# A change to a kernel

A Trainium2 kernel in raw Bass. Each change is traced through the code before it is run; then its result is given, and at the end why.

## The inputs

From the reference program:

~~~python
kernel_name = 'mk_decoder_postln_d2_seqx_r8_53abc7'
~~~

The reference program's inputs, by name, type and shape:

~~~text
x: float32 [32, 64, 256]
ctx_2048: float32 [32, 64, 256]
L0_attn_Wq: float32 [256, 256]
L0_attn_Wk: float32 [256, 256]
L0_attn_Wv: float32 [256, 256]
L0_attn_Wo: float32 [256, 256]
L0_attn_gamma: float32 [16]
L0_attn_beta: float32 [16]
L0_xattn_q_w: float32 [256, 256]
L0_xattn_q_b: float32 [256]
L0_xattn_k_w: float32 [256, 256]
L0_xattn_k_b: float32 [256]
L0_xattn_v_w: float32 [256, 256]
L0_xattn_v_b: float32 [256]
L0_xattn_k_img_w: float32 [256, 256]
L0_xattn_k_img_b: float32 [256]
L0_xattn_v_img_w: float32 [256, 256]
L0_xattn_v_img_b: float32 [256]
L0_xattn_o_w: float32 [256, 256]
L0_xattn_o_b: float32 [256]
L0_xattn_norm_q_w: float32 [256]
L0_xattn_norm_k_w: float32 [256]
L0_xattn_norm_k_img_w: float32 [256]
L0_ffn_Wg: float32 [16, 256]
L0_ffn_W1: float32 [16, 176, 256]
L0_ffn_W3: float32 [16, 176, 256]
L0_ffn_W2: float32 [16, 256, 176]
L0_ffn_Ws1: float32 [352, 256]
L0_ffn_Ws3: float32 [352, 256]
L0_ffn_Ws2: float32 [256, 352]
L1_attn_Wq: float32 [256, 256]
L1_attn_Wk: float32 [256, 64]
L1_attn_Wv: float32 [256, 64]
L1_attn_Wo: float32 [256, 256]
L1_xattn_Wq: float32 [256, 256]
L1_xattn_Wk: float32 [256, 256]
L1_xattn_Wv: float32 [256, 256]
L1_ffn_rw1: float32 [256, 128]
L1_ffn_rw2: float32 [128, 8]
L1_ffn_w1: float32 [8, 256, 1024]
L1_ffn_b1: float32 [8, 1024]
L1_ffn_w2: float32 [8, 1024, 256]
L1_ffn_b2: float32 [8, 256]
~~~

## The kernel

This version passes the check below. Parts that the changes do not touch are left out, as marked.

~~~python
import concourse.bass as bass
from concourse import mybir
from contextlib import ExitStack
import numpy as np
import itertools
F32 = mybir.dt.float32
BF16 = mybir.dt.bfloat16
U32 = mybir.dt.uint32
ACT = mybir.ActivationFunctionType
ALU = mybir.AluOpType
AX = mybir.AxisListType.X
BATCH, SEQ, DIM = 32, 64, 256
# ... lines 13 to 29 left out
HS, SC = SHARED * I0, 3
# ... lines 31 to 48 left out
class Count:
    def __init__(self, es, nc, name, per=1, step=1, counted=None):
# ... lines 51 to 53 left out
        self.total = PAIRS * per * step
# ... lines 55 to 67 left out
        engine = self.uses[i][1]
# ... lines 69 to 79 left out
def busy(nc, bank, block, n, blocks=4):
    dst = bank[:, 0:blocks * P].rearrange("p (c k) -> p c k", k=P)
    for _ in range(n):
        nc.tensor.matmul(dst, block, block.unsqueeze(1).broadcast_to([P, blocks, P]), start=True, stop=True)
PAIRS = TILES // 2
PTOK = 2 * P
RG = 4
def pair_tiles(p):
    return slice(2 * p, 2 * p + 2)
def row_scores(nc, S, still, moving, pair_in_group):
    for t in range(2):
        for m in range(KC):
            for r in range(RG):
                rows = slice(32 * r, 32 * r + 32)
                at = (2 * t + m) * P
                for s in range(PER):
                    seq = (2 * pair_in_group + t) * PER + s
                    last = nc.tensor.matmul(S[r][s * SEQ:(s + 1) * SEQ, at:at + P],
                                            still(rows, m, t, s), moving(rows, m, seq), start=True, stop=True)
    return last
def layer0(nc, es, io, fx):
    PJ, SB, OB = fx.PJ, fx.SB, fx.OB
    X, XTA = fx.X, fx.XT
    ROUNDS = PAIRS + 2
    def inputs_of(g):
        return {name: [(name, g, i) for i in range(n)] for name, n in
                (("la_q", 2), ("la_k", 2), ("la_var", 1), ("la_v", 2), ("xa_k", 2), ("xa_ks", 1), ("xa_kb", 1),
                 ("xa_v", 2))}
    fill = {(i, s): [] for i in range(-1, ROUNDS) for s in range(4)}
    for g in range(GROUPS):
        n, i = inputs_of(g), 2 * (g - 1)
        if g == 0:
            fill[-1, 0] += n["la_q"] + n["la_k"] + n["la_var"] + n["la_v"]
            fill[0, 0] += n["xa_k"]
            fill[0, 1] += n["xa_ks"]
            fill[0, 2] += n["xa_kb"]
            fill[0, 3] += n["xa_v"]
        else:
            fill[i, 0] += n["la_q"]
            fill[i, 1] += n["la_k"]
            fill[i, 2] += n["la_var"]
            fill[i + 1, 0] += n["la_v"]
            fill[i + 1, 1] += n["xa_k"]
            fill[i + 1, 2] += n["xa_ks"]
# ... lines 124 to 138 stand in the diff
        return 16 * (p // 2 + 1 + (p % 2 == 0))
    emptier = {"kv": "A", "up": "A", "la_q": "A", "la_k": "A", "la_var": "D", "la_v": "D", "xa_k": "A", "xa_ks": "D", "xa_kb": "A",
               "xa_v": "D", "la_otr": "A", "la_out": "D", "xa_xtr": "A", "xa_q": "A", "xa_qs": "D", "xa_otr": "A",
               "xa_out": "D", "r_xtr": "A", "r_logit": "D"}
    def la(i):
        return i < PAIRS
    def xa(i):
        return 0 <= i - 1 < PAIRS
    def router(i):
        return 0 <= i - 2 < PAIRS
    uses = list(fill[-1, 0])
    for i in range(ROUNDS):
        uses += fill[i, 0]
        uses += [("r_xtr", i - 2)] * router(i)
        uses += fill[i, 1]
        uses += [("la_otr", i)] * la(i)
        uses += [("r_logit", i - 2)] * router(i)
        uses += [("la_out", i)] * la(i)
        uses += fill[i, 2]
        uses += fill[i, 3]
        uses += [("xa_xtr", i)] * la(i)
        uses += [("xa_otr", i - 1)] * xa(i)
        uses += [("xa_q", i)] * la(i)
        uses += [("xa_out", i - 1)] * xa(i)
        uses += [("xa_qs", i)] * la(i)
    pj = Banks(es, nc, "l0_pj_", PJ, [(u, emptier[u[0]]) for u in uses])
    def sem(name):
        return es.enter_context(nc.semaphore("l0_" + name))
    def count(name, per=1, step=1):
        return Count(es, nc, "l0_" + name, per, step)
    idle = sem("idle")
    fold, folded, zeroed, ld_w, ld_n = sem("fold"), sem("folded"), sem("zeroed"), sem("ld_w"), sem("ld_n")
    ld_x, ld_xt, ld_c = (count(n, step=16) for n in ("ld_x", "ld_xt", "ld_c"))
    ls_full, xs_full, pt_full = count("ls_full"), count("xs_full"), count("pt_full", RG)
    ls_used, xs_used, pt_used = count("ls_used", RG), count("xs_used", RG), count("pt_used", RG)
    lw_ready, xw_ready = count("lw_ready", RG), count("xw_ready", RG)
    lo_full, lo_done, xo_full, xo_done = (count(n, 2) for n in ("lo_full", "lo_done", "xo_full", "xo_done"))
    fx.first_counts = {"pt_full": pt_full, "pt_used": pt_used, "lo_full": lo_full, "lo_done": lo_done,
                       "xo_full": xo_full, "xo_done": xo_done}
    ln1_done, ln2_done = count("ln1_done", 2), count("ln2_done", 2)
    ln1_stats, ln2_stats, ln1_root, ln2_root = (count(n) for n in ("ln1_stats", "ln2_stats", "ln1_root", "ln2_root"))
    biased, q_root, k_root, kx_full = count("biased"), count("q_root"), count("k_root"), count("kx_full")
    WLOADS, NLOADS = 4 * 16, 13 * 16
    with ExitStack() as mem:
        def sb(name, shape):
# ... lines 184 to 201 left out
        XT = sb("XT", [P, KC, PTOK])
# ... lines 203 to 211 left out
        with nc.Block() as block:
            @block.sync
            def _(sp):
# ... lines 215 to 253 left out
                for name, g, n in [use for i in range(-1, ROUNDS) for s in range(4) for use in fill[i, s]]:
                    use = name, g, n
                    if name == "kv":
                        pj.wait_emptied(sp, use)
                        sp.dma_start(fx.kv[g * P:(g + 1) * P, :], kv_staged(g)).then_inc(fx.kv_kept[g % 2], 16)
                        if g % 2 and g // 2 + 2 < PAIRS:
# ... lines 260 to 280 left out
            def _(pool):
# ... lines 282 to 296 left out
                    root(rs[:, n], mv[:, n, :, 1], EPS_LN, done)
                def keys(g):
                    pj.wait_emptied(pool, ("xa_kb", g, 0))
                    own(pool, nc.gpsimd.tensor_tensor(KR, KR, RKB[:].unsqueeze(1).broadcast_to([P, KC, GTOK]),
                                                      ALU.mult))
                    for m in range(KC):
                        for a in range(2):
                            last = nc.gpsimd.tensor_scalar(
                                KX[:, g % 2, m, :, a, :], KR[:, m, :].rearrange("p (s k) -> p s k", s=GSEQ),
                                parn[:, m, a:a + 1], 1.0, ALU.mult, ALU.mult)
                    last.then_inc(kx_full.sem, 1)
                pool.wait_ge(fx.ready, fx.READY)
                pool.wait_ge(ld_n, NLOADS)
                pool.wait_ge(folded, 5)
                for i in range(ROUNDS):
                    if i == PAIRS - 2:
                        pj.wait_full(pool, ("xa_v", GROUPS - 1, 1))
                        nc.gpsimd.memset(fx.S13[:, :, :, HS:], 0.0)
                        nc.gpsimd.memset(fx.S2[:, SC - 1, :], 0.0).then_inc(fx.padded, 1)
                    if la(i):
                        norm_root(i, 0, ln1_stats, ln1_root)
                    for s in range(4):
                        for name, g, _ in fill[i, s]:
                            if name == "xa_ks":
                                pj.wait_emptied(pool, (name, g, 0))
                                nc.gpsimd.tensor_tensor(ks[:], ks[:], fx.neghalf[:, 0:1].broadcast_to([P, TG]),
                                                        ALU.pow).then_inc(k_root.sem, 1)
                            elif name == "xa_kb":
                                keys(g)
                    if la(i):
                        pj.wait_full(pool, ("xa_xtr", i))
                        nc.gpsimd.tensor_tensor(X[:, pair_tiles(i), :], X[:, pair_tiles(i), :],
                                                ob[:].unsqueeze(1).broadcast_to([P, 2, DIM]),
                                                ALU.add).then_inc(biased.sem, 1)
                        pj.wait_emptied(pool, ("xa_qs", i))
                        nc.gpsimd.tensor_tensor(qs[:, i % 2], qs[:, i % 2], fx.neghalf[:, 0:1].broadcast_to([P, 2]),
                                                ALU.pow).then_inc(q_root.sem, 1)
                    if xa(i):
                        norm_root(i - 1, 1, ln2_stats, ln2_root)
            @block.scalar
            def _(act):
                act.wait_ge(fx.ready, fx.READY)
                act.wait_ge(folded, 5)
                act.wait_ge(zeroed, 3)
# ... lines 341 to 347 stand in the diff
                            if g >= 2:
                                act.wait_ge(fx.kv_kept[g % 2], 16 * (g // 2))
                            if g == KV_EARLY:
                                pj.wait_full(act, ("xa_ks", GROUPS - 1, 0))
                            nc.scalar.activation(kv_staged(g), pj.bank(use)[:], ACT.Copy).then_inc(pj.emptied["A"], 1)
                        elif name == "up":
                            pj.wait_full(act, use)
                            if (g, m) == (0, 0):
                                pj.wait_emptied(act, ("la_var", GROUPS - 1, 0))
                                act.wait_ge(kx_full.sem, kx_full.at(GROUPS - 1))
                            nc.scalar.activation(fx.raw[:, m * SC + g, :], pj.bank(use)[:], ACT.Copy).then_inc(
                                pj.emptied["A"], 1)
                        elif name == "la_q":
                            pj.wait_full(act, use)
                            nc.scalar.activation(SQ[:, m, :], pj.bank(use)[:], ACT.Square, bias=cbp[:, 2:3])
                            for a in range(2):
                                last = nc.scalar.activation(
                                    QM[:, g % 2, m, :, a, :], pj.bank(use)[:].rearrange("p (s q) -> p s q", s=GSEQ),
                                    ACT.Identity, bias=cbp[:, a:a + 1], scale=par[:, a:a + 1])
                            last.then_inc(pj.emptied["A"], 1)
                        elif name == "la_k":
                            pj.wait_full(act, use)
                            nc.scalar.activation(SQ[:, KC + m, :], pj.bank(use)[:], ACT.Square, bias=cbp[:, 2:3])
                            nc.scalar.activation(KL[:, g % 2, m, :], pj.bank(use)[:], ACT.Identity,
                                                 bias=cbp[:, 2:3]).then_inc(pj.emptied["A"], 1)
                        elif name == "xa_k":
                            pj.wait_full(act, use)
                            if g:
                                act.wait_ge(kx_full.sem, kx_full.at(g - 1))
                            nc.scalar.activation(SQK[:, m, :], pj.bank(use)[:], ACT.Square, bias=cols[:, 1, m:m + 1])
                            nc.scalar.activation(KR[:, m, :], pj.bank(use)[:], ACT.Identity,
                                                 bias=cols[:, 1, m:m + 1]).then_inc(pj.emptied["A"], 1)
                        elif name == "xa_kb":
                            pj.wait_full(act, use)
                            nc.scalar.activation(RKB[:], pj.bank(use)[:], ACT.Copy).then_inc(pj.emptied["A"], 1)
                def turned_pair(use, dst):
                    pj.wait_full(act, use)
                    nc.scalar.activation(dst.rearrange("p m (t q) -> p t m q", t=2),
                                         pj.bank(use)[:].rearrange("p (t m q) -> p t m q", t=2, m=KC),
                                         ACT.Copy).then_inc(pj.emptied["A"], 1)
                def exps(j, which):
                    act.wait_ge(q_root.sem, q_root.at(j))
                    for r in which:
                        act.wait_ge(xs_used.sem, xs_used.at(j, r))
# ... lines 392 to 436 left out
            def _(dve):
# ... lines 438 to 460 left out
                def inputs(i, s):
                    for use in fill[i, s]:
# ... lines 463 to 584 left out
            def _(pe):
# ... lines 586 to 601 left out
                for v in range(4):
                    for m in range(KC):
                        at = (2 * v + m) * SEQ
                        last = nc.tensor.transpose(OB[1][:, at:at + SEQ], vecs[0:SEQ, v, m * P:(m + 1) * P],
                                                   fx.ident[0:SEQ, 0:SEQ])
# ... lines 607 to 627 left out
                def values(use):
                    _, g, n = use
                    for t in range(2):
                        last = product(nc, pj.bank(use)[:, t * DIM:(t + 1) * DIM], chunks(XTIN, 2 * n + t),
                                       [wv[:, m, :] for m in range(KC)])
                    return last
                def variance_steps(g, step):
                    pj.wait_emptied(pe, ("la_k", g, 1))
                    pj.before_fill(pe, ("la_var", g, 0))
                    for t in range(TG):
                        step(t)
                        last = variances(g, t)
                        if t == 1:
                            pj.before_fill(pe, among[g])
                            (values if g == 0 else keys_and_values)(among[g])
                    last.then_inc(pj.full, 2)
                def inputs(i, s):
                    for use in fill[i, s]:
                        name, g, n = use
                        if use in among.values():
# ... lines 648 to 667 left out
                        elif name == "la_v":
                            last = values(use)
# ... lines 670 to 674 left out
                        elif name == "xa_ks":
                            pj.wait_emptied(pe, ("xa_k", g, 1))
                            for t in range(TG):
                                last = product(nc, bank[:, t:t + 1], chunks(SQK, t), [fx.ones[:, 0:1]] * KC)
                        elif name == "xa_kb":
                            pe.wait_ge(k_root.sem, k_root.at(g))
                            for t in range(TG):
                                last = nc.tensor.matmul(bank[:, t * P:(t + 1) * P], ks[:, t:t + 1].broadcast_to([P, P]),
                                                        fx.ident[:], start=True, stop=True)
# ... lines 684 to 694 left out
                def turn_pair(use, src):
                    pj.before_fill(pe, use)
                    for c in range(4):
                        last = nc.tensor.transpose(pj.bank(use)[:, c * P:(c + 1) * P], src[:, c // 2, c % 2 * P:(c % 2 + 1) * P],
                                                   fx.ident[:])
# ... lines 700 to 707 left out
                for i in range(ROUNDS):
# ... lines 709 to 759 left out
                    def turn_weights(r):
                        pe.wait_ge(xw_ready.sem, xw_ready.at(j, r))
                        for c in range(4):
                            last = nc.tensor.transpose(SB[r][:, c * P:(c + 1) * P], WX[:, r, c * P:(c + 1) * P],
                                                       fx.ident[:])
                        last.then_inc(pt_full.sem, 1)
                    beside = xa(i) and any(u[0] == "la_var" for u in fill[i, 2])
                    if beside:
                        front, (_, g_next, _), _ = fill[i, 2]
                        pj.before_fill(pe, front)
                        keys_and_values(front).then_inc(pj.full, 1)
# ... lines 771 to 807 left out
                    if la(i):
# ... lines 809 to 811 left out
                        for t in range(2):
                            last = product(nc, pj.bank(use)[:, t:t + 1], chunks(SQQ, t), [fx.ones[:, 0:1]] * KC)
                        last.then_inc(pj.full, 1)
I32 = mybir.dt.int32
class Route:
# ... lines 817 to 833 left out
        self.need, self.key, self.exp, self.rank, self.after = (sb(n, [P, 1]) for n in
                                                                ("need", "key", "exp", "rank", "after"))
# ... lines 836 to 849 left out
    def on_pe(self, nc, pe, before, ones, rank_bank, total_bank):
# ... lines 851 to 854 left out
        nc.tensor.matmul(total_bank[:, 0:n], ones[:], flat, start=True, stop=True).then_inc(self.counted, 1)
# ... lines 856 to 935 left out
    def order_on_dve(self, nc, dve, slot_no, ident, tile_row, key_bank, table_bank, fill=None, fills=((), ())):
# ... lines 937 to 953 left out
        do(dve, v.tensor_scalar(self.diag[:], ident, self.key[:, 0:1], None, ALU.mult))
# ... lines 955 to 958 left out
        for i in fills[0]:
            fill(i)
# ... lines 961 to 967 left out
        for i in fills[1]:
            fill(i)
        dve.wait_ge(self.counted, 3)
        v.tensor_copy(self.table[:].rearrange("p i n -> p (i n)"), table_bank[:, 0:3 * n]).then_inc(self.placed, 1)
    def order_on_pe(self, nc, pe, ones, key_bank, table_bank, between=None):
        pe.wait_ge(self.steps.sem, self.key_step)
        nc.tensor.matmul(key_bank[:, 0:P], ones[:], self.diag[:], start=True, stop=True).then_inc(self.counted, 1)
        if between:
            between()
        pe.wait_ge(self.steps.sem, self.table_step)
        nc.tensor.matmul(table_bank[:, 0:3 * self.slot_tiles], ones[:], self.vals[:].rearrange("p i n -> p (i n)"),
                         start=True, stop=True).then_inc(self.counted, 1)
    def ready_on_dve(self, nc, dve, ident, req_bank, ready_bank, ahead, fill=None, fills=((), ())):
# ... lines 981 to 994 left out
        for i in fills[0]:
            fill(i)
        dve.wait_ge(self.counted, 4)
        do(dve, v.tensor_reduce(self.last[0:TILES, :], req_bank[0:TILES, 0:P], AX, ALU.max))
        do(dve, v.tensor_scalar(self.diag[0:TILES, 0:TILES], ident[0:TILES, 0:TILES], self.last[0:TILES, 0:1], None,
                                ALU.mult))
        self.ready_step = do.k
        for i in fills[1]:
            fill(i)
        dve.wait_ge(self.counted, 5)
        v.tensor_copy(self.ready[:], ready_bank[:, 0:TILES]).then_inc(self.placed, 1)
    def ready_on_pe(self, nc, pe, ones, ident, req_bank, ready_bank, between=None):
        pe.wait_ge(self.steps.sem, self.req_step)
        nc.tensor.transpose(req_bank[0:TILES, 0:P], self.req[:], ident[:]).then_inc(self.counted, 1)
        if between:
            between()
        pe.wait_ge(self.steps.sem, self.ready_step)
        nc.tensor.matmul(ready_bank[:, 0:TILES], ones[0:TILES, :], self.diag[0:TILES, 0:TILES],
                         start=True, stop=True).then_inc(self.counted, 1)
PEEL = 7
def tile_pipeline(engine, step, n, visits=(), done=0):
# ... lines 1016 to 1034 left out
def add_rows(nc, pool, fx, t, own, fetch=None):
    rows, x = fx.GA[:, t % 2 * (t < EARLY)], fx.X[:, t, :]
    for k in range(TOP0):
        if fetch:
            fetch(k)
        last = nc.gpsimd.tensor_scalar(rows[:, k], rows[:, k], fx.wt0[:, t, k:k + 1], 1.0, ALU.mult, ALU.mult)
    own(pool, last)
    own(pool, nc.gpsimd.tensor_tensor(rows[:, 0:2], rows[:, 0:2], rows[:, 2:4], ALU.add))
    own(pool, nc.gpsimd.tensor_tensor(x, x, rows[:, 0], ALU.add))
    own(pool, nc.gpsimd.tensor_tensor(x, x, rows[:, 1], ALU.add))
class SecondLayer:
    NORMED = 2
    def __init__(self, es, nc, mem):
        sb = lambda n, shape: mem.enter_context(nc.sbuf_tensor("l1_" + n, shape, F32))
        self.wq, self.wk, self.wv = sb("wq", [P, KC, DIM]), sb("wk", [P, KC, DIM]), sb("wv", [P, KC, SEQ])
        self.wo, self.xwq = sb("wo", [P, KC, DIM]), sb("xwq", [P, KC, DIM])
        self.rw1, self.rw2 = sb("rw1", [P, KC, P]), sb("rw2", [P, E1])
        n = 2 * self.NORMED
        self.st, self.mv, self.rs = sb("st0", [P, n, 6]), sb("mv0", [P, n, 2]), sb("rs0", [P, n])
        self.ld_n = es.enter_context(nc.semaphore("l1_ld_n"))
        self.whole, self.stats, self.root = (es.enter_context(nc.semaphore("l1_first_" + n)) for n in (
            "whole", "stats", "root"))
    def load_weights(self, sp, io):
        for dst, src in ((self.wq, io["sa_wq"]), (self.wk, io["sa_wk"]), (self.wv, io["sa_wv"]), (self.wo, io["sa_wo"]),
                         (self.xwq, io["xb_wq"]), (self.rw1, io["rw1"])):
            sp.dma_start(dst[:], src.rearrange("(m p) o -> p m o", p=P)).then_inc(self.ld_n, 16)
        sp.dma_start(self.rw2[:], io["rw2"]).then_inc(self.ld_n, 16)
    def moments_on_dve(self, nc, dve, X, own):
        dve.wait_ge(self.whole, 1)
        for t in range(2 * self.NORMED):
            last = nc.vector.bn_stats(self.st[:, t, :], X[:, t, :])
        own(dve, last)
        for t in range(2 * self.NORMED):
            last = nc.vector.bn_aggr(self.mv[:, t, :], self.st[:, t, :])
        last.then_inc(self.stats, 1)
    def root_on_pool(self, nc, pool, neghalf, own):
        n = 2 * self.NORMED
        pool.wait_ge(self.stats, 1)
        own(pool, nc.gpsimd.tensor_scalar(self.rs[:], self.mv[:, :, 1], EPS_LN, None, ALU.add))
        nc.gpsimd.tensor_tensor(self.rs[:], self.rs[:], neghalf[:, 0:1].broadcast_to([P, n]), ALU.pow).then_inc(self.root, 1)
    def apply_on_dve(self, nc, dve, X):
        dve.wait_ge(self.root, 1)
        for t in range(2 * self.NORMED):
            nc.vector.tensor_scalar(X[:, t, :], X[:, t, :], self.mv[:, t, 0:1], self.rs[:, t:t + 1], ALU.subtract, ALU.mult)
# ... lines 1079 to 1085 stand in the diff
            return mem.enter_context(nc.sbuf_tensor("m0_" + name, shape, dt))
        def sem(name):
            return es.enter_context(nc.semaphore("m0_" + name))
        r = Route(es, nc, mem, (fx.pos0, fx.wt0), "r0_", E0, TOP0, NGRP, NT, fx.dve_steps)
        W13 = sb("W13", [P, KC, E0, IW])
        W2A, W2B = sb("W2A", [P, E0, DIM]), sb("W2B", [P, E0, DIM])
        S13, S2 = fx.S13, fx.S2
        GS, US, HS_T = (sb("GS", [P, 2, GTOK]), sb("US", [P, 2, GTOK]),
                        fx.raw[:].rearrange("p (g c) t -> p g c t", g=2))
        Z = sb("Z", [P, TILES, DIM])
        XG, XGT = GS[:].rearrange("p a (b d) -> p (a b) d", d=DIM), sb("XGT", [P, 2, KC * P])
        SG, H, HT = sb("SG", [P, 2, I0]), sb("H", [P, 2, I0]), fx.HT
        Y = US[:, 0, :].rearrange("p (b d) -> p b d", d=DIM)
        BT, BH, BU, BY = fx.PJ, fx.SB[0:2], fx.SB[2:4], fx.OB
        ld_sh, ld_w, padded = fx.ld_sh, sem("ld_w"), fx.padded
        sh_full, sh_used, sh_h = sem("sh_full"), sem("sh_used"), sem("sh_h")
        z_full, z_used = sem("z_full"), sem("z_used")
        sent, in_place, z_added = [sem(f"sent{b}") for b in range(2)], sem("in_place"), sem("z_added")
        slots, rows_out = (x.rearrange("(s p) d -> p s d", p=P) for x in (fx.xs, fx.ys))
        ld_x = [sem(f"ld_x{b}") for b in range(4)]
        t_full, t_used = sem("t_full"), sem("t_used")
        u_full, gate, h_done = sem("u_full"), sem("gate"), sem("h_done")
        ht_full, ht_used = sem("ht_full"), sem("ht_used")
        y_full, y_used = sem("y_full"), sem("y_used")
        stored = [sem(f"stored{b}") for b in range(2)]
        due, gathered = sem("due"), [sem(f"gathered{b}") for b in range(2)]
        with nc.Block() as block:
            @block.sync
            def _(sp):
                for b in range(2):
                    sp.sem_inc(stored[b], 16)
                sp.wait_ge(fx.slots_zeroed, 32)
                for m in range(KC):
                    sp.dma_start(W13[:, m], io["w13"][m, :, 0:E0, :]).then_inc(ld_w, 16)
                sp.dma_start(W2A[:], io["w2"][0:P, 0:E0, :]).then_inc(ld_w, 16)
                sp.wait_ge(padded, 2)
                sp.dma_start(W2B[0:KI], io["w2"][P:I0, 0:E0, :]).then_inc(ld_w, 16)
                sp.wait_ge(r.placed, 2)
                def load(j, b, checked=None):
                    if checked is not None:
                        need = sp.value_load(r.tneed[0:1, bass.ds(checked, 1)], min_val=1, max_val=TILES)
                    s = sp.value_load(r.tslot[0:1, bass.ds(j, 1)], min_val=0, max_val=NT - 1)
                    sp.wait_ge(t_full, j + 1)
                    if checked is not None:
# ... lines 1130 to 1152 left out
            def _(pool):
                nc.gpsimd.memset(HT, 0.0)
                nc.gpsimd.memset(W2B[:], 0.0).then_inc(padded, 1)
                for c in range(SC):
# ... lines 1157 to 1159 left out
                for n in range(SC, POOL_GATES):
                    g, c = divmod(n, SC)
# ... lines 1162 to 1210 left out
            def _(act):
                act.wait_ge(padded, 2)
                for c in range(SC):
                    nc.scalar.activation(HS_T[:, 0, c, :], HS_T[:, 0, c, :], ACT.Silu).then_inc(sh_used, 2)
                for g in range(GROUPS):
                    for c in range(SC if g else 0):
                        n = SC * g + c
                        act.wait_ge(sh_full, 2 * (n - SC) + 1)
                        if n >= SC + 2:
                            act.wait_ge(sh_h, n - 1)
                        nc.scalar.activation(GS[:, n % 2, :], BT[0][:], ACT.Silu).then_inc(sh_used, 1)
                        act.wait_ge(sh_full, 2 * (n - SC) + 2)
# ... lines 1223 to 1229 left out
                for p in range(PAIRS - 2, PAIRS):
# ... lines 1231 to 1236 left out
                def silu(j, b):
                    act.wait_ge(u_full, j + 1)
                    nc.scalar.activation(SG[:, b % 2, :], BU[b % 2][:, 0:I0], ACT.Silu).then_inc(gate, 1)
# ... lines 1240 to 1244 left out
                    s = act.value_load(r.tslot[0:1, bass.ds(j, 1)], min_val=0, max_val=NT - 1)
                    act.wait_ge(y_used, j + 1)
                    act.dma_start(rows_out[:, bass.ds(s, 1), :], Y[:, b % 2, :].unsqueeze(1)).then_inc(stored[b % 2], 16)
                def step(j, b, ahead):
                    if follows(ahead, 3):
                        rows(j + 3, b + 3)
                    if follows(ahead, 2):
                        silu(j + 2, b + 2)
                    if follows(ahead, 1):
                        turned_product(j + 1, b + 1)
                    store(j, b)
                def load(j, b):
                    need = act.value_load(r.tneed[0:1, j:j + 1], min_val=1, max_val=TILES)
                    s = act.value_load(r.tslot[0:1, j:j + 1], min_val=0, max_val=NT - 1)
                    act.wait_ge(t_full, j + 1)
                    act.wait_ge(in_place, need)
                    act.dma_start(XG[:, b, :].unsqueeze(1), slots[:, bass.ds(s, 1), :]).then_inc(ld_x[b], 16)
                act.wait_ge(sh_h, SC * GROUPS)
                act.wait_ge(r.placed, 2)
                for j in range(4):
                    load(j, j)
                rows(0, 0)
                load(4, 0)
                rows(1, 1)
                load(5, 1)
                silu(0, 0)
                rows(2, 2)
                load(6, 2)
                silu(1, 1)
                turned_product(0, 0)
                tile_pipeline(act, step, NT)
            @block.vector
            def _(dve):
                def slot_numbers():
                    r.steps(dve, nc.vector.tensor_reduce(fx.slot_no[:, 1:2], fx.before[:], AX, ALU.add))
                    r.steps(dve, nc.vector.tensor_scalar(fx.slot_no[:, 0:1], fx.slot_no[:, 1:2], -1.0, float(P - 1),
                                                         ALU.mult, ALU.add))
                    r.steps(dve, nc.vector.tensor_scalar(fx.slot_no[:, 1:2], fx.slot_no[:, 0:1], float(P), 0.0,
                                                         ALU.mult, ALU.add))
                r.on_dve(nc, dve, fx.LG[:], fx.tri[:], fx.last_first[:, 0:E0], fx.thresholds[:], BH[0], BH[1], slot_numbers)
                dve.wait_ge(sh_h, POOL_GATES)
                def gated(n):
                    g, c = divmod(n, SC)
                    dve.wait_ge(sh_used, 2 * n + 2)
                    dve.wait_ge(z_full, 2 * (g - 1))
# ... lines 1290 to 1299 stand in the diff
                                            ALU.mult).then_inc(h_done, 1)
                def step(j, b, ahead):
                    if follows(ahead, 2):
                        product(j + 2, b + 2)
                    dve.wait_ge(y_full, j + 1)
                    dve.wait_ge(stored[b % 2], 8 * (j + (2 - b % 2)))
                    nc.vector.tensor_copy(Y[:, b % 2, :], BY[b % 2][:, 0:DIM]).then_inc(y_used, 1)
                product(0, 0)
                product(1, 1)
                tile_pipeline(dve, step, NT, ((56, lambda: fx.l1.moments_on_dve(nc, dve, fx.X, r.steps)),
                                              (68, lambda: fx.l1.apply_on_dve(nc, dve, fx.X))))
            @block.tensor
            def _(pe):
                pe.sem_inc(t_full, 4)
                def shared_up(g, parts=range(SC)):
                    for c in parts:
                        n = SC * g + c
                        for i in range(2):
                            if n > SC:
                                pe.wait_ge(sh_used, 2 * n - 1 + i)
                            product(nc, BT[i][:], [S13[:, m, i, c * P:(c + 1) * P] for m in range(KC)],
                                    [fx.XT[:, m, g * GTOK:(g + 1) * GTOK] for m in range(KC)]).then_inc(sh_full, 1)
                def shared_down(g):
                    pe.wait_ge(sh_h, SC * (g + 1))
                    for i in range(2):
                        p = 2 * g + i
                        if p >= 2:
                            pe.wait_ge(z_used, p - 1)
                        for t in range(2):
                            tok = slice((2 * i + t) * P, (2 * i + t + 1) * P)
                            last = product(nc, BY[p % 2][:, t * DIM:(t + 1) * DIM],
                                           [HS_T[:, g % 2, c, tok] for c in range(SC)], [S2[:, c, :] for c in range(SC)])
                        last.then_inc(z_full, 1)
                shared_up(1)
                shared_down(0)
# ... lines 1335 to 1344 stand in the diff
                    return pe.value_load(r.texp[0:1, bass.ds(j, 1)], min_val=0, max_val=E0 - 1)
                def rows(j, b):
                    pe.wait_ge(ld_x[b], 4 * (j - b) + 16)
                    for m in range(KC):
                        last = nc.tensor.transpose(BT[b % 2][:, m * P:(m + 1) * P], XG[:, b, m * P:(m + 1) * P],
                                                   fx.ident[:])
                    last.then_inc(t_full, 1)
                def gate_up(j, b):
                    e = expert(j)
                    pe.wait_ge(t_used, j + 1)
                    for m in range(KC):
                        last = nc.tensor.matmul(BU[b % 2][:, 0:IW], XGT[:, b % 2, m * P:(m + 1) * P],
                                                W13[:, m, bass.ds(e, 1), :], start=m == 0, stop=m == KC - 1)
                    last.then_inc(u_full, 1)
                def turn_product(j, b):
                    pe.wait_ge(h_done, j + 1)
                    nc.tensor.transpose(BH[b % 2][:, 0:P], H[:, b % 2, 0:P], fx.ident[:])
                    nc.tensor.transpose(BH[b % 2][0:KI, P:2 * P], H[:, b % 2, P:I0], fx.ident[:]).then_inc(ht_full, 1)
                def step(j, b, ahead):
                    if follows(ahead, 3):
                        rows(j + 3, (b + 3) % 4)
                    if follows(ahead, 2):
                        gate_up(j + 2, b + 2)
                    if follows(ahead, 1):
                        turn_product(j + 1, b + 1)
                    e = expert(j)
                    if not follows(ahead, 2):
                        pe.wait_ge(y_used, j - 1)
                    pe.wait_ge(ht_used, j + 1)
                    nc.tensor.matmul(BY[b % 2][:, 0:DIM], HT[:, b % 2, 0, :], W2A[:, bass.ds(e, 1), :],
                                     start=True, stop=False)
                    nc.tensor.matmul(BY[b % 2][:, 0:DIM], HT[:, b % 2, 1, :], W2B[:, bass.ds(e, 1), :],
                                     start=False, stop=True).then_inc(y_full, 1)
                pe.wait_ge(r.placed, 3)
                pe.wait_ge(ld_w, 64)
                busy(nc, BH[0], fx.ones[:], 4)
                pe.wait_ge(sh_used, 2 * SC * GROUPS)
                pe.wait_ge(z_used, PAIRS)
                rows(0, 0)
                rows(1, 1)
                busy(nc, BH[0], fx.ones[:], 2)
                gate_up(0, 0)
                rows(2, 2)
                gate_up(1, 1)
                turn_product(0, 0)
                tile_pipeline(pe, step, NT)
                busy(nc, BH[0], fx.ones[:], 5)
def layer1(nc, es, io, fx):
    PJ, SB, OB, X = fx.PJ, fx.SB, fx.OB, fx.X
    ROUNDS = range(-1, PAIRS + 2)
    def has(p):
        return 0 <= p < PAIRS
    uses = []
    for i in ROUNDS:
# ... lines 1399 to 1406 left out
        uses += [("r1_logit", 0)] * (i == PAIRS + 1)
# ... lines 1408 to 1417 left out
    def kv_at(p):
        return 16 * (PAIRS // 2 + (p % 2 == 0)) + 32 * (p // 2 + 1)
# ... lines 1420 to 1423 left out
        count(n, fx.first_counts[n].per, counted=fx.first_counts[n]) for n in (
            "pt_full", "pt_used", "lo_full", "lo_done", "xo_full", "xo_done"))
# ... lines 1426 to 1433 left out
    with ExitStack() as mem:
# ... lines 1435 to 1441 left out
        XT = sb("XT", [P, KC, PTOK])
# ... lines 1443 to 1460 left out
        with nc.Block() as block:
            @block.sync
            def _(sp):
# ... lines 1464 to 1471 left out
                for p in range(2, PAIRS):
# ... lines 1473 to 1476 left out
            def _(pool):
# ... lines 1478 to 1501 left out
                for i in ROUNDS:
# ... lines 1503 to 1518 left out
                    if NORMED <= i + 2 < PAIRS:
# ... lines 1520 to 1525 left out
            def _(act):
# ... lines 1527 to 1541 left out
                for i in ROUNDS:
# ... lines 1543 to 1602 left out
                    if i == PAIRS + 1:
                        pj.wait_emptied(act, ("r1_h", PAIRS - 2))
                        for lo in range(0, (PAIRS - 1) * PTOK, GTOK):
                            part = HR[:, lo:min(lo + GTOK, (PAIRS - 1) * PTOK)]
# ... lines 1607 to 1616 left out
                    if has(i - 2):
# ... lines 1618 to 1620 left out
                        if i - 2 < PAIRS - 1:
# ... lines 1622 to 1639 left out
            def _(dve):
# ... lines 1641 to 1645 left out
                nc.vector.tensor_copy(one_hot[:], fx.ident[:]).then_inc(masked, 1)
# ... lines 1647 to 1686 left out
                for i in ROUNDS:
# ... lines 1688 to 1716 left out
                    if NORMED <= i + 2 < PAIRS:
# ... lines 1718 to 1721 left out
                    if NORMED <= i + 2 < PAIRS:
# ... lines 1723 to 1744 left out
            def _(pe):
                pe.wait_ge(first.ld_n, NLOADS)
                pe.wait_ge(masked, 4)
                def turn_pair(use, src):
                    pj.before_fill(pe, use)
                    for c in range(4):
                        last = nc.tensor.transpose(pj.bank(use)[:, c * P:(c + 1) * P],
                                                   src[:, c // 2, c % 2 * P:(c % 2 + 1) * P], fx.ident[:])
# ... lines 1753 to 1774 left out
                for i in ROUNDS:
# ... lines 1776 to 1799 left out
                    if has(j):
                        if last_rounds:
                            busy(nc, SB[0], fx.ones[:], 4)
                        pj.wait_emptied(pe, ("xb_q", j))
                        turn_pair(("xb_qtr", j), QN)
                    if last_rounds:
                        busy(nc, SB[0], fx.ones[:], 1, 2)
                    if has(i - 2):
# ... lines 1808 to 1810 left out
                        for c in range(4):
                            last = nc.tensor.transpose(pj.bank(use)[:, c * P:(c + 1) * P],
                                                       O2[:, c // 2, c % 2 * P:(c % 2 + 1) * P], fx.ident[:])
# ... lines 1814 to 1817 left out
                    if last_rounds:
                        busy(nc, SB[0], fx.ones[:], 1, 2 if has(j) else 4)
                    if has(i - 2):
# ... lines 1821 to 1823 left out
                        for c in range(4):
                            last = nc.tensor.transpose(pj.bank(use)[:, c * P:(c + 1) * P],
                                                       OT2[:, c // 2, c % 2].rearrange("p s q -> p (s q)"), fx.ident[:])
                        last.then_inc(pj.full, 1)
                    if last_rounds:
                        busy(nc, SB[0], fx.ones[:], 1, 2)
# ... lines 1830 to 1834 left out
                    if has(i):
                        for r in range(RG):
                            pe.wait_ge(w_ready.sem, w_ready.at(i, r))
                            for c in range(4):
                                last = nc.tensor.transpose(SB[r][:, c * P:(c + 1) * P], W[:, r, c * P:(c + 1) * P],
                                                           fx.ident[:])
# ... lines 1841 to 1872 left out
                    if i == PAIRS + 1:
# ... lines 1874 to 1880 left out
                    if last_rounds:
                        busy(nc, OB[0], fx.ones[:], 1, 2)
# ... lines 1883 to 1891 left out
                    if last_rounds:
                        busy(nc, OB[0], fx.ones[:], 1, 2)
# ... lines 1894 to 1899 left out
                    if has(j):
                        if last_rounds:
                            busy(nc, OB[0], fx.ones[:], 1, 2)
# ... lines 1903 to 1920 left out
                busy(nc, OB[0], fx.ones[:], 1, 2)
                use = ("r1_logit", 1)
                pj.before_fill(pe, use)
                pj.wait_emptied(pe, ("r1_h", PAIRS - 1))
# ... lines 1925 to 1928 left out
def moe1(nc, es, io, fx):
# ... lines 1930 to 1932 left out
    AHEAD, LAG, POOL_WRITES = 2, 2, PAIRS - 2
    with ExitStack() as mem:
# ... lines 1935 to 1951 left out
        BT, BU, BH, BY = fx.PJ, fx.SB[0:2], fx.SB[2:4], fx.OB
# ... lines 1953 to 1966 left out
        SIDE = ["z"] + [("turned", g) for g in range(GROUPS)] + [("rest", p) for p in range(PAIRS)]
        def side(what):
            return BH[SIDE.index(what) % 2]
        with nc.Block() as block:
            @block.sync
            def _(sp):
# ... lines 1973 to 2014 left out
                for p in range(POOL_WRITES, PAIRS):
# ... lines 2016 to 2019 left out
                sp.wait_ge(written_late, 16 * (PAIRS - POOL_WRITES))
            @block.gpsimd
            def _(pool):
# ... lines 2023 to 2057 left out
                for p in range(PAIRS + 2):
                    if p < PAIRS:
                        gather(p)
                    if 0 <= p - 1 < PAIRS:
# ... lines 2062 to 2065 left out
            def _(act):
# ... lines 2067 to 2072 left out
                def gelu(j, b):
                    for i in range(2):
                        act.wait_ge(u_full, 2 * j + i + 1)
                        for c in range(HC):
                            at = i * HC + c
                            last = nc.scalar.activation(HT[:, b % 2, at, :], BU[i][:, c * P:(c + 1) * P], ACT.Gelu,
# ... lines 2079 to 2110 left out
            def _(dve):
                r.on_dve(nc, dve, fx.LG1[:], fx.tri[:], fx.last_first[:, 0:E1], fx.thresholds[:], BH[0], BH[1])
                r.order_on_dve(nc, dve, fx.slot_no[:], fx.ident[:], fx.tile_row[:], BT[0], BT[1])
                r.ready_on_dve(nc, dve, fx.ident[:], BU[0], BU[1], 1)
# ... lines 2115 to 2154 left out
                for p in range(PAIRS):
# ... lines 2156 to 2165 left out
                for p in range(PAIRS):
# ... lines 2167 to 2181 left out
                finish(PAIRS - 1)
            @block.tensor
            def _(pe):
                pe.sem_inc(t_full, 4)
                pe.sem_inc(h_gelu, 2)
                r.on_pe(nc, pe, fx.before, fx.ones, BH[0], BH[1])
                nc.tensor.matmul(BY[0][:, 0:TOP1 * TILES * E1], fx.ones[:], r.hot[:].rearrange("p k t e -> p (k t e)"),
                                 start=True, stop=True).then_inc(used_full, 1)
                r.order_on_pe(nc, pe, fx.ones, BT[0], BT[1])
                r.ready_on_pe(nc, pe, fx.ones, fx.ident, BU[0], BU[1])
                def sides(lo, hi):
                    def visit():
                        for u in range(lo, hi):
# ... lines 2195 to 2201 left out
                            elif SIDE[u][0] == "turned":
                                g = SIDE[u][1]
                                for t in range(TG):
                                    last = nc.tensor.transpose(side(SIDE[u])[0:E2, t * P:(t + 1) * P],
                                                               AC[:, g * TG + t, :], fx.ident[:])
# ... lines 2207 to 2219 left out
                def rows(j, b):
                    pe.wait_ge(ld_x[b], 4 * (j - b) + 16)
                    for m in range(KC):
                        last = nc.tensor.transpose(BT[b % 2][:, m * P:(m + 1) * P],
                                                   XG[:, b, m * P:(m + 1) * P], fx.ident[:])
                    last.then_inc(t_full, 1)
                def up(j, b):
                    pe.wait_ge(t_used, j + 1)
                    pe.wait_ge(ld_w1[b], 8 * (j - b) + 32)
                    for i in range(2):
                        pe.wait_ge(h_gelu, 2 * j + i + 1)
                        for c in range(HC):
                            for m in range(KC):
                                lo = (i * HC + c) * P
                                last = nc.tensor.matmul(BU[i][:, c * P:(c + 1) * P], w1[:, b, m, lo:lo + P],
# ... lines 2235 to 2250 left out
                busy(nc, BH[0], fx.ones[:], 5)
                rows(0, 0)
                rows(1, 1)
                busy(nc, BH[0], fx.ones[:], 2)
# ... lines 2255 to 2263 left out
def decoder(nc, io):
    es = ExitStack()
    with es:
        fx = Fixed()
# ... lines 2268 to 2270 left out
        fx.PJ, fx.SB, fx.OB = banks[0:2], banks[2:6], banks[6:8]
        fx.ident, fx.ones = sb("ident", [P, P]), sb("ones", [P, P])
        fx.cmask = sb("cmask", [P, SEQ])
        fx.cneg = sb("cneg", [P, SEQ])
        fx.hm16 = sb("hm16", [P, 8])
        fx.hm8 = sb("hm8", [P, 16])
        fx.neghalf, fx.epsln, fx.epsrms = sb("neghalf", [P, 1]), sb("epsln", [P, 1]), sb("epsrms", [P, 1])
        fx.NS0 = (TOKENS * TOP0 + E0 * (P - 1)) // P
        fx.NS1 = (TOKENS * TOP1 + E1 * (P - 1)) // P
        rows = fx.NS0 * P
        fx.xs, fx.ys = (nc.dram_tensor(n, (rows, DIM), F32).ap() for n in ("xs", "ys"))
        fx.xs1, fx.ys1 = (nc.dram_tensor(n, (rows, DIM), F32).ap() for n, rows in
                          (("xs1", fx.NS1 * P), ("ys1", fx.NS1 * P)))
        fx.kv = nc.dram_tensor("kv", (TOKENS, 2 * DIM), F32).ap()
        fx.kv_kept, fx.ld_kc = ([es.enter_context(nc.semaphore(f"{n}{b}")) for b in range(2)] for n in ("kv_kept", "ld_kc"))
        fx.tri = sb("tri", [P, NGRP, NGRP])
        fx.last_first = sb("last_first", [P, E0])
        fx.before = sb("before", [P, P])
        fx.thresholds = sb("thresholds", [P, TILES])
        fx.tile_row = sb("tile_row", list(io["tile_row"].shape))
        fx.slot_no = sb("slot_no", [P, 2])
        fx.dve_steps, fx.pool_steps = (Steps(es.enter_context(nc.semaphore(n))) for n in ("dve_steps", "pool_steps"))
        fx.slots_zeroed = es.enter_context(nc.semaphore("slots_zeroed"))
        fx.slots_zeroed1 = es.enter_context(nc.semaphore("slots_zeroed1"))
        fx.LG1 = sb("LG1", [P, TILES, E1])
        early = es.enter_context(ExitStack())
        fx.raw = early.enter_context(nc.sbuf_tensor("raw", [P, 2 * SC, GTOK], F32, side="right"))
        fx.zeros, fx.LG = (early.enter_context(nc.sbuf_tensor(n, shape, F32, side="right")) for n, shape in (
            ("zeros", [P, DIM]), ("LG", [P, TILES, E0])))
        fx.inputs, fx.S2 = (early.enter_context(nc.sbuf_tensor(n, shape, F32, side="right")) for n, shape in (
            ("inputs", [P, 2, KC, GTOK]), ("S2", [P, SC, DIM])))
        fx.S13 = fx.inputs[:].rearrange("p a m t -> p (a m t)")[:, 0:KC * 2 * SC * P].rearrange(
            "p (m i h) -> p m i h", m=KC, i=2)
        fx.HT = fx.inputs[:].rearrange("p a m t -> p (a m t)")[:, KC * 2 * SC * P:].rearrange(
            "p (b c t) -> p b c t", b=2, c=2)
        fx.padded, fx.ld_sh = (es.enter_context(nc.semaphore(n)) for n in ("padded", "ld_sh"))
        (fx.pos0, fx.wt0), (fx.pos1, fx.wt1) = (
            (es.enter_context(nc.sbuf_tensor(n + "pos", [P, TILES, k], U32)), sb(n + "wt", [P, TILES, k]))
            for n, k in (("r0_", TOP0), ("r1_", TOP1)))
        fx.ready = es.enter_context(nc.semaphore("constants"))
        fx.READY = 15 * 16
        with nc.Block() as block:
            @block.scalar
            def _(act):
                for dst, src in ((fx.ident, io["ident"]), (fx.ones, io["ones"]), (fx.cmask, io["cmask"]), (fx.cneg, io["cneg"]),
# ... lines 2316 to 2320 left out
        fx.X, fx.GA = sb("X", [P, TILES, DIM]), sb("GA", [P, 2, TOP0, DIM])
        with ExitStack() as turned:
            fx.XT = turned.enter_context(nc.sbuf_tensor("XT", [P, KC, TOKENS], F32))
# ... lines 2324 to 2331 left out
def layouts(a):
# ... lines 2333 to 2347 left out
    ar["ident"], ar["ones"] = np.eye(P, dtype=f), np.ones((P, P), f)
# ... lines 2349 to 2392 left out
~~~

## The check

Each version is built for the chip and then run in the instruction-level simulator with its race detector on. The run must end, and the outputs must be finite and agree with the reference within bounds. A version can fail by a data race, a semaphore race, a deadlock, NaN or inf, wrong values, a read of memory that it has not written, or a refusal by the build. The simulator fills memory that was never written with NaN and refuses most reads of bytes that still belong to an earlier tile.

## Change 1, to the kernel above

~~~diff
--- before.py
+++ after.py
@@ -124,15 +124,17 @@
             fill[i + 1, 3] += n["xa_kb"] + n["xa_v"]
     kv_tiles = iter(("kv", t, 0) for t in range(TILES))
     among = {0: ("la_v", 0, 0)}
+    n_kb = inputs_of(0)["xa_kb"]
     for g in range(1, GROUPS):
         front, among[g] = next(kv_tiles), next(kv_tiles)
-        fill[2 * (g - 1), 2] = [front] + fill[2 * (g - 1), 2] + [among[g]]
+        late = n_kb if g == 1 else []
+        fill[2 * (g - 1), 2] = [front] + [u for u in fill[2 * (g - 1), 2] if u not in late] + [among[g]] + late
     KV_EARLY = 2 * (GROUPS - 1)
     for i, counts in ((PAIRS - 2, (2, 1, 1, 1)), (PAIRS - 1, (2, 1, 1, 1)), (PAIRS, (0, 0, 0, 0))):
         for s, n in enumerate(counts):
             fill[i, s] += [next(kv_tiles) for _ in range(n)]
     raw_chunks = iter(range(2 * SC))
-    for i, counts in ((PAIRS, (2, 1, 1, 1)), (PAIRS + 1, (1, 0, 0, 0))):
+    for i, counts in ((PAIRS, (1, 1, 1, 1)), (PAIRS + 1, (2, 0, 0, 0))):
         for s, n in enumerate(counts):
             fill[i, s] += [("up", c % SC, c // SC) for c in itertools.islice(raw_chunks, n)]
     def context_at(p):
@@ -341,7 +343,7 @@
                 def inputs(i, s, later=False):
                     for use in fill[i, s]:
                         name, g, m = use
-                        if (use in among.values()) != later:
+                        if (use in among.values() or use in n_kb) != later:
                             continue
                         if name == "kv":
                             pj.wait_full(act, use)
@@ -1079,7 +1081,7 @@
 def moe0(nc, es, io, fx):
     NT = fx.NS0
     IW, KI = 2 * I0, I0 - P
-    POOL_GATES = 2 * SC
+    POOL_GATES = 3 * SC
     FIRST, CHECKED = 7, 32
     with ExitStack() as mem:
         def sb(name, shape, dt=F32):
@@ -1290,10 +1292,9 @@
                     nc.vector.tensor_tensor(HS_T[:, g % 2, c, :], GS[:, n % 2, :], US[:, n % 2, :],
                                             ALU.mult).then_inc(sh_h, 1)
                 r.order_on_dve(nc, dve, fx.slot_no[:], fx.ident[:], fx.tile_row[:], BU[0], BU[1], gated,
-                               ((POOL_GATES, POOL_GATES + 1), (POOL_GATES + 2,)))
+                               ((), (POOL_GATES,)))
                 r.ready_on_dve(nc, dve, fx.ident[:], BU[0], BU[1], 2, gated,
-                               ((POOL_GATES + 3,), (POOL_GATES + 4,)))
-                gated(POOL_GATES + 5)
+                               ((POOL_GATES + 1,), (POOL_GATES + 2,)))
                 def product(j, b):
                     dve.wait_ge(gate, j + 1)
                     nc.vector.tensor_tensor(H[:, b % 2, :], BU[b % 2][:, I0:IW], SG[:, b % 2, :],
@@ -1335,10 +1336,10 @@
                 shared_up(2, (0,))
                 r.on_pe(nc, pe, fx.before, fx.ones, BH[0], BH[1])
                 shared_up(2, (1, 2))
-                r.order_on_pe(nc, pe, fx.ones, BU[0], BU[1], lambda: shared_down(1))
-                shared_up(3, (0,))
-                r.ready_on_pe(nc, pe, fx.ones, fx.ident, BU[0], BU[1], lambda: shared_up(3, (1,)))
-                shared_up(3, (2,))
+                shared_down(1)
+                r.order_on_pe(nc, pe, fx.ones, BU[0], BU[1], lambda: shared_up(3, (0,)))
+                shared_up(3, (1,))
+                r.ready_on_pe(nc, pe, fx.ones, fx.ident, BU[0], BU[1], lambda: shared_up(3, (2,)))
                 shared_down(2)
                 shared_down(3)
                 def expert(j):
~~~

### Trace

1. The hunks in order.
   - Hunk 1a (layer0 `fill`): `fill[0, 2]` is reordered so `("xa_kb",0,0)` comes last. It touches the use order of the PJ banks and the counters `pj.full` and `pj.emptied`.
   - Hunk 1b: the `up` counts become (1,1,1,1) and (2,0,0,0). PJ use order and `fx.raw` chunks are touched.
   - Hunk 2 (ACT `inputs`): `use in n_kb` joins the deferred set.
   - Hunk 3: `POOL_GATES` goes from 6 to 9. Pool, DVE, `sh_h`, `GS`, `US` and `HS_T` are touched.
   - Hunk 4 (DVE): the `gated` fills become 9 / 10 / 11.
   - Hunk 5 (PE): `shared_down(1)` and `shared_up(3, ...)` move around the routing matmuls.

2. Hunk 1a by hand. Before the loop, `fill[0, 2]` is `[xa_kb0, la_var1]`: the g=0 entry, then g=1 with i=0. The old list was `[kv0, xa_kb0, la_var1, kv1]`; the new one is `[kv0, la_var1, kv1, xa_kb0]`. For g=2 and 3, `late` is empty and the list stays `[kv, la_var, kv]`. Does the three-way unpack `front, (_, g_next, _), _ = fill[i, 2]` break on four elements? It runs only under `beside = xa(i) and ...`, and `xa(0)` is `0 <= -1`, false. Rounds 2 and 4 still have three elements.

3. PE side of round 0. `variance_steps(1, ...)` fills la_var1, fills `among[1]` = kv1 at t == 1, and ends with `last.then_inc(pj.full, 2)`. That double increment needs the two uses to be adjacent. They are at n+1 and n+2 in the new list, as they were at n+2 and n+3 in the old. xa_kb0 follows at n+3, and PE `inputs` skips only `among` members, so it is issued after the pair. With two PJ banks, kv1 reuses kv0's bank, xa_kb0 reuses la_var1's, and the two xa_v0 uses take those of kv1 and xa_kb0. Each bank's previous use is emptied by A or D without needing a later use.

4. ACT side. `pj.emptied["A"]` is counted in use order, so ACT must empty kv0, kv1, xa_kb0. The first call handles kv0 (la_var has no ACT branch) and skips kv1 and xa_kb0. The `later=True` call goes through `fill[0, 2]` in order: kv1, then xa_kb0. Without hunk 2, xa_kb0 would have come before kv1. The place of the deferred call is in omitted lines, but kv1 already needed it in round 0 before `xa_xtr`, the next A use, so xa_kb0 fits right after kv1.

5. Can this deadlock with Pool? PE's xa_kb0 waits `k_root.at(0)`. Pool raises it after `norm_root(0, 0, ...)`, which waits on `ln1_stats`. In `uses`, `("la_out", 0)` stands before `fill[0, 2]`, so the layer-norm input does not sit behind xa_kb0. Pool's `keys(0)` waits for xa_kb0 emptied and comes before `biased`, which waits for xa_xtr of round 0; PE issues that after `fill[0, 3]`. Moving kb later in the same slot adds no backward edge.

6. Buffers of the moved use. `ks` is rewritten only for xa_ks1 in `fill[1, 2]`; PE issues that after xa_kb0, and its full count follows kb's matmuls. `RKB` and `KR` for g=1 are guarded by `act.wait_ge(kx_full.sem, kx_full.at(g - 1))` in xa_k1. Nothing is overwritten early.

7. Hunk 1b. The old counts were 5+1 and the new ones are 4+2; six chunks either way, with the same (c, i) order. Chunk 0 is still first and carries the `(g, m) == (0, 0)` waits. `ROUNDS = PAIRS + 2`, so round 9 exists and already held one chunk. The two consecutive uses there alternate banks, with ACT emptying in the same order. Every `fx.raw[:, m * SC + g, :]` is still written before moe0.

8. Hunk 3: Pool now gates n = 3..8, and n = 6..8 writes `HS_T[:, 0, c]`, the slot that `shared_down(0)` reads. DVE's `gated` has `dve.wait_ge(z_full, 2 * (g - 1))`; Pool's corresponding lines are left out. Does anything printed order the overwrite? `GS`/`US` for n=6 come from ACT after `sh_full >= 7` and 8. PE raises those in `shared_up(2, (0,))`, issued after `shared_down(0)`. The Trainium skill's TensorE page states that matmuls start and complete in program order, so the reads of slot 0 are over before ACT can produce the operands of gate 6. The order is carried by `sh_full`, then `sh_used`.

9. `sh_h` now counts Pool up to 9, then DVE. `dve.wait_ge(sh_h, POOL_GATES)` becomes 9 and precedes `order_on_dve`. Can 9 be reached without DVE? Gate 8 needs ACT n=8, which needs `sh_full` 12 and `sh_h >= 7`. PE gives 12 after `shared_up(2, (1, 2))`, past `r.on_pe`, whose DVE partner is before the wait. PE's n=8 waits `sh_used` 15 and 16, met by ACT n=7. So 9 arrives, and DVE's increments 10..12 follow it; two engines never race on a value.

10. PE order for the shared expert, old: up1, down0, up2, down1, up3, down2, down3. New: the same sequence, with only the routing matmuls interleaved differently. `shared_down(1)` needs `sh_h >= 6` (Pool) and `z_used` 1 and 2, after up2 as before.

11. Interleaving with the routing steps.
   - `order_on_pe`: the key matmul, then n=9 (`sh_used` 17 and 18, met by ACT n=8), then the wait on `table_step`. DVE passes the key part with empty `fills[0]`; the second fill is `gated(9)`, needing `sh_used` 20 and `z_full` 4. PE has already issued n=9 and `shared_down(1)`.
   - PE n=10 needs `sh_used` 20; ACT n=10 needs `sh_h >= 9`.
   - `ready_on_pe`: the transpose, then n=11 (`sh_used` 22). DVE `gated(10)` needs 22, from the n=10 already issued. ACT n=11 needs `sh_h >= 10`, from `gated(9)`.
   - `ready_step = do.k` is taken before `gated(11)`, so PE's ready matmul does not wait on it; `gated(11)` needs 24, after n=11.
   - `shared_down(2)` needs 9 and `shared_down(3)` needs 12.

   No cycle.

12. PSUM banks: `shared_up` writes BT (PJ), `shared_down` BY (OB), the routing steps BU (SB[2:4]). The new neighbours share no bank. Pool reads only `GS` and `US` in SBUF, legal for GpSimd. The reuse of `GS` as `XG` waits `sh_h >= SC * GROUPS` = 12, covering Pool's and DVE's reads alike.

13. Weighing up: no fault follows from the printed lines. The riskiest access is Pool's new write of `HS_T[:, 0, c]` for n=6..8; it is closed by `sh_full` from `shared_up(2, ...)`, issued behind `shared_down(0)` on an in-order PE. The remaining doubt is in the omitted Pool and ACT bodies. The forecast is that the version passes.

Verdict before the run: it passes the check (chance of passing: 84 in 100).

### Result

The version passed the check. It also gave the right result on a Trainium2 chip.

## Why change 1 passed

A near version failed with a data race:

~~~text
RaceCondition: Single-core race (core 0)
READ(XT) without proper synchronization with prior op WRITE(XT) which is Activation instruction #47, but this READ is only synchronized with Activation instructions through #46. The current op is SDMA packets on HWDGE queue of SP (qSPDynamicHW) engines 0,1,2,3,4,5,6,7,8,9,10,11,12,13,14,15 (#25 on engine 0).
Prior Instruction I-376 : ACT Activation wait:S[l0_pj_full]>=19 out=[dt.float32@XT_set+3584:[[4096, 128], [1, 512]]] in=[dt.float32@bank0_set:[[512, 128], [1, 512]], 0, 1, 0] func=ActivationFunctionType.Copy  update:S[l0_pj_emptiedA]++1
[cut]
~~~

From that version to this one:

~~~diff
--- before.py
+++ after.py
@@ -344,5 +344,5 @@
                     for use in fill[i, s]:
                         name, g, m = use
-                        if (use in among.values()) != later:
+                        if (use in among.values() or use in n_kb) != later:
                             continue
                         if name == "kv":
~~~

The fragile place is ACT's order of emptying the PJ banks. `fill[0, 2]` is now kv0, la_var1, kv1, xa_kb0, while ACT defers kv1 (`among`) to a later call. `use in n_kb` defers xa_kb0 as well, so the `later` call empties kv1, then xa_kb0, in use order.

Without it, ACT empties xa_kb0 in the first call. Kv1 should be the 13th "A" emptying and xa_kb0 the 14th, so xa_kb0's increment lets SP's `pj.wait_emptied(sp, use)` for kv1 pass early (the counting lines of `Banks` are left out). SP's DMA can then read `kv_staged` before kv1's copy has written it.

The message fits: I-376 is an ACT Copy of 512 columns from bank0 into XT, waiting `l0_pj_full` >= 19. Kv1 is the 19th use, in bank 0. The read is an SP DMA, synchronized only through Activation #46, one short of #47. The message names the read only as "#25 on engine 0", without an instruction id; the kv1 store is likely.

The deciding rule comes from the code: one counter serves all ACT emptyings, so ACT must increment it in the order of `uses`.

In moe0, Pool's reuse of `HS_T[:, 0, c]` stays behind `shared_down(0)`, through `sh_full` and `sh_used`.

The trace in hindsight. Step 4 decided it: it says "Without hunk 2, xa_kb0 would have come before kv1", which is the near version's fault. It did not carry this on to SP's early DMA.

Step 6 is false in "`ks` is rewritten only for xa_ks1": groups 2 and 3 rewrite it too, in `fill[3, 2]` and `fill[5, 2]`; these also come after xa_kb0. Step 12's "the routing steps BU (SB[2:4])" leaves out `r.on_pe`, which uses `BH`, `SB[0:2]`; the banks remain disjoint from BT and BY.

Step 4 inferred where the deferred call stands; steps 5, 8 and 11 rested partly on left-out lines of Pool, ACT and `Route`. The passing simulator run and the right result on the chip settle those doubts for this version.

To carry over. When a change reorders uses that share one completion counter, check that the engine raising the counter handles them in the new order, deferred calls included, and trace every waiter (here an SP DMA) that would pass on another use's increment.
